# A change to a kernel

A Trainium2 kernel in raw Bass. Each change is traced through the code before it is run; then its result is given, and at the end why.

## The inputs

From the reference program:

~~~python
kernel_name = 'mk_adj_resnorm_d2_adj_r2_f76ee5'
~~~

The reference program's inputs, by name, type and shape:

~~~text
x: float32 [16, 512, 128]
adj: float32 [16, 512, 512]
nodemask: float32 [16, 512]
L0_gnn_weight: float32 [5, 128, 128]
L0_gnn_w_ih: float32 [384, 128]
L0_gnn_w_hh: float32 [384, 128]
L0_gnn_b_ih: float32 [384]
L0_gnn_b_hh: float32 [384]
L1_gnn_W1: float32 [5, 128, 256]
L1_gnn_b1: float32 [5, 256]
L1_gnn_W2: float32 [5, 256, 128]
L1_gnn_b2: float32 [5, 128]
L1_gnn_fusion_w: float32 [5]
~~~

## The kernel

This version passes the check below. Parts that the changes do not touch are left out, as marked.

~~~python
from contextlib import ExitStack
import concourse.bass as bass
from concourse import mybir
ALU = mybir.AluOpType
ACT = mybir.ActivationFunctionType
AX_X = mybir.AxisListType.X
F32 = mybir.dt.float32
F16 = mybir.dt.float16
U32 = mybir.dt.uint32
P = 128
B, N, D = 16, 512, 128
L = 5
NI = N // P
K = B * L
LAST = K - B
GROUPS = [list(range(25)), [0, 1, 2, 3, 4, 5, 6, 7, 8], [0, 9, 10, 11, 12, 13, 14],
          [6, 7, 8, 12, 13, 14], [3, 4, 5, 9, 10, 11]]
G = len(GROUPS)
HID = 256
NH = HID // P
Q = 4
S = P // Q
NC = B // Q
EPS = 1e-5
WARM_UP = 7
WSCALE = 1024.0
UNSCALE = 1.0 / WSCALE
MIDDLE = (14, 62)
SEGMENTS = [0, (1, 13), 13, MIDDLE, 62, 63, 64, 65, 66, 67, 68, 69, 70, (71, 79), 79]
assert (B, L) == (16, 5)
PARTS = [(0, 2), (2, 3), (3, 4)]
JOBS = G * len(PARTS)
PE_END = [("conv", 1), ("step", 80), ("conv", 2), ("step", 81)] + [("conv", t) for t in range(3, JOBS + 3)]
ACT_END = [("conv", 1), ("step", 80), ("conv", 2), ("conv", 3), ("conv", 4), ("conv", 5), ("block", 0), ("conv", 6),
# ... lines 35 to 37 left out
DVE_END = [("step", 80), ("step", 81), ("conv", 3), ("step", 82), ("conv", 4), ("step", 83)] + [
# ... lines 39 to 41 left out
    ("conv", t) for t in range(15, JOBS + 4)] + [("stats", 2), ("out", 2)]
def walk(eng, iteration, before=None):
    for seg in SEGMENTS:
        if isinstance(seg, int):
            if before and seg in before:
                before[seg]()
            iteration(seg, seg)
        else:
            with eng.Fori(seg[0], seg[1] - 3, 4) as k0:
                for j in range(4):
                    iteration(k0 + j, seg[0] + j)
def finish(order, iteration, **parts):
    for what, n in order:
        if what == "step":
            iteration(n, n)
        else:
            parts[what](n)
def job_of(j):
    return (j % G, *PARTS[j // G])
def members_of(g, flat):
    rows = S if max(GROUPS[g]) >= S // 2 else S // 2
    return flat.rearrange("p (x n) -> p x n", n=S)[:, :, 0:rows]
def graph_of(k):
    return k % B if isinstance(k, int) else (k & (B - 1))
def layer_of(k):
    return k // B if isinstance(k, int) else (k >> 4)
def half(k):
    return k // 2 if isinstance(k, int) else (k >> 1)
def quarter(k):
    return k // 4 if isinstance(k, int) else (k >> 2)
def runs_of(members):
    runs = []
    for m in members:
        if runs and runs[-1][-1] == m - 1:
            runs[-1].append(m)
        else:
            runs.append([m])
    return runs
def one(i):
    return slice(i, i + 1) if isinstance(i, int) else bass.ds(i, 1)
def graph_net_kernel(nc, x, adj, nodemask, weight, w_ih, w_hh, b_ih, b_hh, W1, b1, W2, b2, fusion_w, out):
    ctx = ExitStack()
    with ctx:
        def sb(name, shape, dt):
            return ctx.enter_context(nc.sbuf_tensor(name, shape, dt))
        def pb(name, shape):
            return ctx.enter_context(nc.psum_tensor(name, shape, F32))
        def sem(name):
            return ctx.enter_context(nc.semaphore(name))
        A16 = sb("A16", [P, B, NI, N], F16)
        HT = sb("HT", [P, B, 2, N], F16)
        H = sb("H", [P, B, N], F32)
        AS = sb("AS", [P, 2, NI, N], F32)
        XS = sb("XS", [P, 4, NI, D], F32)
        NAT = sb("NAT", [P, 2, 2, NI, D], F16)
        AG = sb("AG", [P, 2, 2, N], F16)
        HF = sb("HF", [P, 2, N], F32)
        Y = sb("Y", [P, 4, NI, D], F32)
        R = sb("R", [P, N], F32)
        Z = sb("Z", [P, N], F32)
        T = sb("T", [P, N], F32)
        NN = sb("NN", [P, N], F32)
        E = sb("E", [P, N], F32)
        WC = sb("WC", [P, L, 2, 3, D], F16)
        WH = sb("WH", [P, 2, 3, D], F16)
        BRZ = sb("BRZ", [P, 2], F32)
        BHN = sb("BHN", [P, 1], F32)
        IDF = sb("IDF", [P, P], F32)
        I32 = sb("I32", [P, S], F32)
        rows_m, rows_i, rows_h, rows_1 = 0, B * NI, B * NI + 3, B * NI + 6
        ROWS = sb("ROWS", [rows_1 + G * NH, P], F32)
        COLS = sb("COLS", [P, rows_1 + G * NH], F32)
        MASK = COLS[:, 0:rows_i].rearrange("p (b i) -> p b i", b=B)
        BI = COLS[:, rows_i:rows_h]
        BH = COLS[:, rows_h:rows_1]
        B1 = COLS[:, rows_1:].rearrange("p (g j) -> p g j", g=G)
        ST = sb("ST", [P, NI, 6], F32)
        MV = sb("MV", [P, 4 + len(PARTS), NI, 2], F32)
        VE = sb("VE", [P, 4 + len(PARTS), NI + 1], F32)
        RS = sb("RS", [P, 4 + len(PARTS), NI + 1], F32)
        NB = sb("NB", [P, 4, NI], F32)
        NHALF = sb("NHALF", [P, G * NC], F32)
        BD = sb("BD", [P, G, NC, Q, S], F32)
        X1 = sb("X1", [P, NC, D], F32)
        CM = sb("CM", [P, G, S], F32)
        CMT = sb("CMT", [P, G, S], F32)
        FW = sb("FW", [P, G], F32)
        FS = sb("FS", [P, 4], F32)
        MS = sb("MS", [P, G], F32)
        DEG = sb("DEG", [P, 3, G * NC], F32)
        DG = [DEG[:, i, :] for i in range(3)]
        scr = A16[:, B - 4:B, :, :].rearrange("p b i n -> p (b i n)").bitcast(F32)
        off = [0]
        def scratch(n):
            off[0] += n
            assert off[0] <= 4 * NI * N // 2
            return scr[:, off[0] - n:off[0]]
        WL = scratch(L * D).rearrange("p (l e) -> p l e", l=L)
        WLT = scratch(L * D).rearrange("p (l e) -> p l e", l=L)
        WI = scratch(3 * D).rearrange("p (g e) -> p g e", g=3)
        WHS = scratch(3 * D).rearrange("p (g e) -> p g e", g=3)
        WIT = scratch(3 * D)
        y_flat = Y[:, :, :, :].rearrange("p s i d -> p (s i d)")
        y_end = G * NC * S
        AM = y_flat[:, 0:y_end].rearrange("p (g c m) -> p g c m", g=G, c=NC)
        AT = y_flat[:, y_end:2 * y_end].rearrange("p (g c m) -> p g c m", g=G, c=NC)
        AB = y_flat[:, 2 * y_end:2 * y_end + NC * S].rearrange("p (c m) -> p c m", c=NC)
        AMF = y_flat[:, 0:y_end].rearrange("p (x m) -> p x m", m=S)
# ... lines 150 to 154 left out
        YM = as_flat[:, w_end:w_end + NI * D].rearrange("p (i d) -> p i d", i=NI)
        lateA = A16[:, :, :, :].rearrange("p b i n -> p (b i n)").bitcast(F32)
        YT = lateA[:, 0:G * N].rearrange("p (g n) -> p g n", g=G)
        H1 = lateA[:, G * N:3 * G * N].rearrange("p (g j n) -> p g j n", g=G, j=NH)
        S2 = lateA[:, 3 * G * N:4 * G * N].rearrange("p (g c e) -> p g c e", g=G, c=NC)
        U = lateA[:, 4 * G * N:(4 * G + 2) * N].rearrange("p (s c e) -> p s c e", s=2, c=NC)
        FU = lateA[:, (4 * G + 2) * N:(4 * G + 3) * N].rearrange("p (c e) -> p c e", c=NC)
        ZO = lateA[:, (4 * G + 3) * N:(4 * G + 4) * N].rearrange("p (c e) -> p c e", c=NC)
# ... lines 163 to 165 left out
        pIN = pb("pIN", [P, N])
# ... lines 167 to 169 left out
        MERGE = (pF, pAG, pR, pHN, pZ)
# ... lines 171 to 174 left out
        ld_r = sem("ld_r")
        ld_c = sem("ld_c")
        ld_f = sem("ld_f")
        ld_g = sem("ld_g")
# ... lines 179 to 189 left out
        chain = sem("chain")
        deg_v = sem("deg_v")
        BD_STEPS = 4 + Q
        bd_p = sem("bd_p")
        am_p = sem("am_p")
        nat_hi = sem("nat_hi")
        nat_lo = sem("nat_lo")
        a_cast = sem("a_cast")
        turn = [sem(f"turn{i}") for i in range(2)]
        hm = sem("hm")
        ag_mm = sem("ag_mm")
        ag_hi = sem("ag_hi")
        ag_lo = sem("ag_lo")
        r_mm = sem("r_mm")
        in_mm = sem("in_mm")
        z_mm = sem("z_mm")
        sig_r = sem("sig_r")
        sig_z = sem("sig_z")
        t_v = sem("t_v")
        u_v = sem("u_v")
        n_a = sem("n_a")
        d_v = sem("d_v")
        e_v = sem("e_v")
        h_v = sem("h_v")
        h_hi = sem("h_hi")
        h_lo = sem("h_lo")
        f_mm = sem("f_mm")
        f_ym = sem("f_ym")
        f_y = sem("f_y")
        f_st = sem("f_st")
        f_mv = sem("f_mv")
        f_var = sem("f_var")
        f_rs = sem("f_rs")
        f_nb = sem("f_nb")
# ... lines 224 to 239 left out
        def _(sp):
            def load_x(slot, b):
                sp.dma_start(XS[:, slot, :, :],
                             x[one(b), :, :].rearrange("b (i p) d -> p (b i) d", p=P)).then_inc(ld_x[slot], 16)
            def load_a(slot, b):
                sp.dma_start(AS[:, slot, :, :],
                             adj[one(b), :, :].rearrange("b (i p) n -> p (b i) n", p=P)).then_inc(ld_a[slot], 16)
            sp.dma_start(WI, w_ih.rearrange("(g c) d -> c g d", c=P)).then_inc(ld_w, 16)
            sp.dma_start(WHS, w_hh.rearrange("(g c) d -> c g d", c=P)).then_inc(ld_w, 16)
# ... lines 249 to 258 left out
            def transpose_x(b, s):
                sp.wait_ge(nat_lo, b + 1)
                sp.dma_start_transpose(HT[:, one(b), :, :].rearrange("p b h (i n) -> p (b h i) n", i=NI),
                                       NAT[:, s % 2, :, :, :].rearrange("p h i d -> p (h i d)"))\
                    .then_inc(turn[s % 2], 16)
            def transpose_h(k, s, b):
                sp.wait_ge(ag_mm, k - 1)
                sp.dma_start_transpose(NAT[:, s % 2, :, :, :].rearrange("p h i d -> p (h i) d"),
                                       HT[:, one(b), :, :].rearrange("p b h n -> p (b h n)"))\
                    .then_inc(turn[s % 2], 16)
            def next_a(k, s):
                sp.wait_ge(a_cast, k - 1)
                load_a(s % 2, k)
            def next_x(k, s):
                sp.wait_ge(nat_lo, k - 3)
                load_x(s % 4, k)
            def late_loads():
                for b in range(4):
                    sp.wait_ge(nat_lo, B - 3 + b)
                    load_x(b, b)
                for q in range(Q):
                    sp.dma_start(AB[S * q:S * q + S, :, :],
                                 adj.rearrange("(c q) n m -> q n c m", q=Q)[q, 0:S, :, 0:S]).then_inc(ld_c, 16)
                sp.wait_ge(a_cast, B)
                sp.dma_start(W1S, W1.rearrange("g d e -> d g e")).then_inc(ld_g, 16)
                sp.dma_start(W2S, W2.rearrange("g (j h) e -> h g j e", j=NH)).then_inc(ld_g, 16)
                sp.dma_start(B2S, b2.partition_broadcast(P)).then_inc(ld_g, 16)
            def store_y(b, slot):
                if isinstance(b, int) and b >= B - 2:
                    sp.wait_ge(f_dn, b - (B - 3))
                else:
                    sp.wait_ge(f_on, b + 1)
                sp.dma_start(out[one(b), S:P, :].rearrange("b p d -> p (b d)"),
                             Y[S:P, slot, 0, :]).then_inc(st_y[slot], 16)
                sp.dma_start(out[one(b), P:N, :].rearrange("b (i p) d -> p (b i) d", p=P),
                             Y[:, slot, 1:NI, :]).then_inc(st_y[slot], 16)
            def next_x_again(f, slot):
                sp.wait_ge(f_y, f + 1)
                load_x(slot, f + 4)
# ... lines 298 to 340 left out
            for slot in range(4):
                sp.wait_ge(st_y[slot], 32 * (B // 4))
            sp.wait_ge(st_z, 16 * NC)
        @block.gpsimd
        def _(pool):
            nc.gpsimd.memset(IDF[:, :], 0.0).then_inc(ident, 1)
            pool.wait_ge(ident, 1)
            nc.gpsimd.affine_select(out=IDF[:, :], in_=IDF[:, :], compare_op=ALU.not_equal, fill=1.0,
                                    base=0, pattern=[[-1, P]], channel_multiplier=1).then_inc(ident, 1)
            nc.gpsimd.memset(NHALF[:, :], -0.5)
            nc.gpsimd.memset(CM[:, :, :], 0.0).then_inc(masks0, 1)
            pool.wait_ge(masks0, 1)
            for g, members in enumerate(GROUPS):
                for run in runs_of(members):
                    last = nc.gpsimd.memset(CM[:, g, run[0]:run[-1] + 1], 1.0)
            last.then_inc(masks0, 1)
            def natural_lo(k, s):
                pool.wait_ge(nat_hi, k + 1)
                nc.gpsimd.tensor_tensor(NAT[:, s % 2, 1, :, :], XS[:, s % 4, :, :], NAT[:, s % 2, 0, :, :],
                                        ALU.subtract).then_inc(nat_lo, 1)
            def iteration(k, s):
                if LAST <= s - 1 < K - 1:
                    pool.wait_ge(n_a, k)
                    pool.wait_ge(h_v, k - 1)
                    nc.gpsimd.tensor_tensor(E[:, :], H[:, one(graph_of(k - 1)), :], NN[:, :],
                                            ALU.subtract).then_inc(d_v, 1)
                if s + 3 < B:
                    natural_lo(k + 3, s + 3)
                if s + 2 < B:
                    b = graph_of(k + 2)
                    pool.wait_ge(turn[s % 2], 16 * (half(k + 2) + 1))
                    nc.gpsimd.tensor_tensor(H[:, one(b), :], HT[:, one(b), 0, :], HT[:, one(b), 1, :],
                                            ALU.add).then_inc(hm, 1)
                if LAST <= s - 3 < K - 1:
                    f, slot = k - 3 - LAST, (s - 3) % 4
                    pool.wait_ge(f_ym, f + 1)
                    if s - 3 >= LAST + 4:
                        pool.wait_ge(st_y[slot], 32 * quarter(f))
                    pool.wait_ge(ld_x[slot], 16 * (B // 4) + 16 * (quarter(f) + 1))
                    nc.gpsimd.tensor_tensor(Y[:, slot, :, :], YM[:, :, :], XS[:, slot, :, :],
                                            ALU.add).then_inc(f_y, 1)
                if LAST <= s - 4 < K:
                    f, w = k - 4 - LAST, (s - 4) % 4
                    pool.wait_ge(f_var, f + 1)
                    nc.gpsimd.tensor_tensor(RS[:, w, :], VE[:, w, :], NHALF[:, 0:NI + 1], ALU.pow).then_inc(f_rs, 1)
            natural_lo(0, 0)
            natural_lo(1, 1)
            natural_lo(2, 2)
            for b in range(2):
                pool.wait_ge(turn[b], 16)
                nc.gpsimd.tensor_tensor(H[:, b, :], HT[:, b, 0, :], HT[:, b, 1, :], ALU.add).then_inc(hm, 1)
            def prepare_adjacency():
                g_ = nc.gpsimd
                n = [0]
                def link(ins):
                    n[0] += 1
                    ins.then_inc(bd_p, 1)
                    pool.wait_ge(bd_p, n[0])
                pool.wait_ge(ld_c, 16 * Q)
                for g in range(G):
                    last = g_.tensor_tensor(AM[:, g, :, :], AB[:, :, :],
                                            CM[:, g:g + 1, :].to_broadcast([P, NC, S]), ALU.mult)
                link(last)
                link(g_.tensor_tensor(AMF, AMF, I32[:, None, :].to_broadcast([P, G * NC, S]), ALU.add))
                g_.memset(BD[:, :, :, :, :].rearrange("p g c q s -> p (g c q s)"), 0.0).then_inc(am_p, 1)
                pool.wait_ge(deg_v, 1)
                link(g_.tensor_tensor(DG[1], DG[0], NHALF[:, :], ALU.pow))
                link(g_.tensor_tensor(DG[2], DG[2], DG[1], ALU.mult))
                g_.tensor_tensor(AMF, AMF, DG[2][:, :, None].to_broadcast([P, G * NC, S]), ALU.mult).then_inc(am_p, 1)
                pool.wait_ge(deg_v, 2)
                pool.wait_ge(am_p, 2)
                for q in range(Q):
                    rows = slice(S * q, S * q + S)
                    link(g_.tensor_tensor(BD[rows, :, :, q, :].rearrange("p g c s -> p (g c) s"),
                                            AT[rows, :, :, :].rearrange("p g c m -> p (g c) m"),
                                            DG[2][rows, :, None].to_broadcast([S, G * NC, S]), ALU.mult))
                assert n[0] == BD_STEPS
            walk(pool, iteration, {62: prepare_adjacency})
            for k in range(K, K + 4):
                iteration(k, k)
            for part, (c0, c1) in enumerate(PARTS):
                pool.wait_ge(z_v, 3 * part + 3)
                nc.gpsimd.tensor_tensor(RS[:, 4 + part, c0:c1], VE[:, 4 + part, c0:c1], NHALF[:, c0:c1],
                                        ALU.pow).then_inc(z_p, 1)
        @block.tensor
        def _(pe):
            mm = nc.tensor.matmul
            pe.wait_ge(ident, 2)
            for _ in range(WARM_UP):
                mm(pAG[:, 0:P], IDF[:, :], IDF[:, :], start=True, stop=True)
            pe.wait_ge(ld_w, 16 * 2)
            for g in range(3):
                nc.tensor.transpose(pR[:, g * D:(g + 1) * D], WI[:, g, :], IDF[:, :])
            last = None
            for g in range(3):
                last = nc.tensor.transpose(pZ[:, g * D:(g + 1) * D], WHS[:, g, :], IDF[:, :])
            last.then_inc(prep_t, 1)
            pe.wait_ge(ld_l, 16)
            for l in range(4):
                nc.tensor.transpose(pIN[:, l * D:(l + 1) * D], WL[:, l, :], IDF[:, :])
            nc.tensor.transpose(pHN[:, 0:D], WL[:, 4, :], IDF[:, :]).then_inc(prep_t, 1)
            def aggregate(k, s):
                b = graph_of(k)
                if s < B - 1:
                    pe.wait_ge(nat_lo, k + 1)
                    pe.wait_ge(a_cast, k + 1)
                else:
                    if s == B - 1:
                        pe.wait_ge(nat_lo, B)
# ... lines 450 to 453 left out
                for h in range(2):
                    for i in range(NI):
                        last = mm(pA2[:, s % 2, :], NAT[:, s % 2, h, i, :], A16[:, one(b), i, :],
                                  start=(h == 0 and i == 0), stop=(h == 1 and i == NI - 1))
                last.then_inc(ag_mm, 1)
            def split_product(bank, w_hi, w_lo, v_hi, v_lo, start, stop):
                mm(bank[:, :], w_hi, v_hi, start=start, stop=False)
                mm(bank[:, :], w_hi, v_lo, start=False, stop=False)
                return mm(bank[:, :], w_lo, v_hi, start=False, stop=stop)
            def gates(k, s, between):
                b = graph_of(k)
                l = layer_of(k) if MIDDLE[0] <= s < MIDDLE[1] else s // B
                ht = [HT[:, one(b), h, :] for h in range(2)]
                pe.wait_ge(turn[s % 2], 16 * (half(k) + 1))
                if s == 0:
# ... lines 469 to 475 left out
                if s > 0:
                    pe.wait_ge(sig_z, k)
                split_product(pZ, WH[:, 0, 1, :], WH[:, 1, 1, :], ht[0], ht[1], True, False)
                between()
                ag = [AG[:, s % 2, h, :] for h in range(2)]
                def wc(h, g):
                    if isinstance(l, int):
                        return WC[:, l, h, g, :]
                    return WC[:, one(l), h, g, :].rearrange("p l d -> p (l d)")
                pe.wait_ge(ag_lo, k + 1)
                split_product(pR, wc(0, 0), wc(1, 0), ag[0], ag[1], False, True).then_inc(r_mm, 1)
                if s > 0:
                    pe.wait_ge(u_v, k)
                split_product(pIN, wc(0, 2), wc(1, 2), ag[0], ag[1], True, True).then_inc(in_mm, 1)
                split_product(pZ, wc(0, 1), wc(1, 1), ag[0], ag[1], False, True).then_inc(z_mm, 1)
            def back(k, s):
                pe.wait_ge(h_v, k + 1)
                if s > LAST:
                    pe.wait_ge(f_ym, k - LAST)
                for i in range(NI):
                    last = nc.tensor.transpose(pF[:, i * P:(i + 1) * P], HF[:, s % 2, i * P:(i + 1) * P], IDF[:, :])
                last.then_inc(f_mm, 1)
            def iteration(k, s):
                if s + 1 < K:
                    aggregate(k + 1, s + 1)
                if s < K:
                    gates(k, s, lambda: back(k - 2, s - 2) if s - 2 >= LAST else None)
                elif s - 2 < K:
                    back(k - 2, s - 2)
            pe.wait_ge(prep_v, 1)
            for l in range(L):
                if l == 3:
                    pe.wait_ge(prep_v, 2)
                mm(MERGE[l][:, 0:3 * D], WLT[:, l, :], WIT, start=True, stop=True).then_inc(prep_t, 1)
            aggregate(0, 0)
            pe.wait_ge(ld_r, 16 * 4)
            rows = ROWS.shape[0]
            nc.tensor.transpose(pIN[:, 0:rows], ROWS[:, :], IDF[0:rows, 0:rows]).then_inc(prep_t, 1)
            banks_s, banks_d = (pHN, pIN), (pA2[:, 0, :], pA2[:, 1, :])
            def conv_a(j):
                g, c0, c1 = job_of(j)
                if j == 0:
                    pe.wait_ge(ld_g, 48)
                    pe.wait_ge(bd_p, BD_STEPS)
                if g == 0:
                    pe.wait_ge(f_nb, Q * c1)
                if j >= 1:
                    pe.wait_ge(c_ae, j)
                for c in range(c0, c1):
                    last = mm(members_of(g, pAG[:, c * P:(c + 1) * P]), X1[:, c, :],
                              members_of(g, BD[:, g, c, :, :].rearrange("p q n -> p (q n)")),
                              start=True, stop=True)
                last.then_inc(c_a, 1)
            def conv_b(j):
                g, c0, c1 = job_of(j)
                pe.wait_ge(c_ae, j + 1)
                for h, bank in enumerate((pR, pZ)):
                    if j == 0:
                        pe.wait_ge((sig_r, sig_z)[h], K)
                    if j >= 1:
                        pe.wait_ge(c_be, NH * (j - 1) + h + 1)
                    mm(members_of(g, bank[:, c0 * P:c1 * P]), W1S[:, g, h * P:(h + 1) * P],
                       members_of(g, YT[:, g, c0 * P:c1 * P]), start=True, stop=True).then_inc(c_b, 1)
            def conv_s(j):
                g, c0, c1 = job_of(j)
                pe.wait_ge(c_be, NH * (j + 1))
                if j == 0:
                    pe.wait_ge(u_v, K)
                if j >= 2:
                    pe.wait_ge(c_se, j - 1)
# ... lines 546 to 551 left out
            def conv_d(j):
                g, c0, c1 = job_of(j)
                pe.wait_ge(c_se, j + 1)
                if j >= 2:
                    pe.wait_ge(c_u, j - 1)
                bank = banks_d[j % 2]
                for c in range(c0, c1):
                    last = mm(bank[:, c * P:(c + 1) * P], BD[:, g, c, :, :].rearrange("p q n -> p (q n)"),
                              S2[:, g, c, :], start=True, stop=True)
                last.then_inc(c_d, 1)
            def conv_turn(t):
                for fn, lag in ((conv_b, 1), (conv_a, 0), (conv_s, 2), (conv_d, 3)):
                    if 0 <= t - lag < JOBS:
                        fn(t - lag)
# ... lines 566 to 568 left out
        def _(act):
            def natural_hi(k, s):
                act.wait_ge(ld_x[s % 4], 16 * (quarter(k) + 1))
                if s >= 2:
                    act.wait_ge(ag_mm, k - 1)
                    act.wait_ge(turn[s % 2], 16 * half(k))
                nc.scalar.activation(NAT[:, s % 2, 0, :, :], XS[:, s % 4, :, :], ACT.Copy).then_inc(nat_hi, 1)
            def aggregated_hi(k, s):
                act.wait_ge(ag_mm, k + 1)
                if s >= 2:
                    act.wait_ge(z_mm, k - 1)
                nc.scalar.activation(AG[:, s % 2, 0, :], pA2[:, s % 2, :], ACT.Copy).then_inc(ag_hi, 1)
            def state_hi(k, s):
                act.wait_ge(h_v, k + 1)
                b = graph_of(k)
                nc.scalar.activation(HT[:, one(b), 0, :], H[:, one(b), :], ACT.Copy).then_inc(h_hi, 1)
            def normalise(k, s, blocks=range(NI)):
                if 0 in blocks:
                    act.wait_ge(f_nb, k - LAST + 1)
                w = s % 4
                for i in blocks:
                    last = nc.scalar.activation(Y[:, w, i, :], Y[:, w, i, :], ACT.Identity,
                                                bias=NB[:, w, i:i + 1], scale=RS[:, w, i:i + 1])
                if NI - 1 in blocks:
                    last.then_inc(f_on, 1)
            def iteration(k, s):
                if s + 1 < K:
                    aggregated_hi(k + 1, s + 1)
                if s + 3 < B:
                    natural_hi(k + 3, s + 3)
                if LAST <= s - 5 < K:
                    normalise(k - 5, s - 5)
                if s < K:
                    act.wait_ge(r_mm, k + 1)
                    if s > 0:
                        act.wait_ge(t_v, k)
                    nc.scalar.activation(R[:, :], pR[:, :], ACT.Sigmoid, bias=BRZ[:, 0:1], scale=UNSCALE)\
                        .then_inc(sig_r, 1)
                if s < K:
                    if 0 <= s - 1 < LAST:
                        state_hi(k - 1, s - 1)
                    act.wait_ge(z_mm, k + 1)
                    if s > 0:
                        act.wait_ge(e_v, k)
                    nc.scalar.activation(Z[:, :], pZ[:, :], ACT.Sigmoid, bias=BRZ[:, 1:2], scale=UNSCALE)\
                        .then_inc(sig_z, 1)
                    act.wait_ge(u_v, k + 1)
                    if s > 0:
                        act.wait_ge(h_v, k)
                    nc.scalar.activation(NN[:, :], T[:, :], ACT.Tanh, bias=BI[:, 2:3], scale=UNSCALE)\
                        .then_inc(n_a, 1)
            act.dma_start(FW[:, :], fusion_w.partition_broadcast(P)).then_inc(ld_f, 16)
            for b in range(2):
                act.dma_start(XS[:, b, :, :], x[b, :, :].rearrange("(i p) d -> p i d", p=P)).then_inc(ld_x[b], 16)
            act.wait_ge(fw_max, 1)
            nc.scalar.activation(FW[:, :], FW[:, :], ACT.Exp, bias=FS[:, 0:1], scale=1.0).then_inc(prep_a, 1)
            natural_hi(0, 0)
            natural_hi(1, 1)
            act.wait_ge(prep_t, 1)
            nc.scalar.activation(WH[:, 0, :, :].rearrange("p g d -> p (g d)"), pZ[:, 0:3 * D], ACT.Copy,
                                 scale=WSCALE).then_inc(w_hi, 1)
            for l in range(L):
                act.wait_ge(prep_t, 3 + l)
                nc.scalar.activation(WC[:, l, 0, :, :].rearrange("p g d -> p (g d)"), MERGE[l][:, 0:3 * D],
                                     ACT.Copy, scale=WSCALE).then_inc(w_hi, 1)
            aggregated_hi(0, 0)
            natural_hi(2, 2)
            act.wait_ge(cols_v, 1)
            def conv_turn(t):
                if 0 <= t - 1 < JOBS:
                    j = t - 1
                    g, c0, c1 = job_of(j)
                    for h, bank in enumerate((pR, pZ)):
                        act.wait_ge(c_b, NH * j + h + 1)
                        nc.scalar.activation(members_of(g, H1[:, g, h, c0 * P:c1 * P]),
                                             members_of(g, bank[:, c0 * P:c1 * P]), ACT.Relu,
                                             bias=B1[:, g, h:h + 1]).then_inc(c_be, 1)
                if 0 <= t < JOBS:
                    g, c0, c1 = job_of(t)
                    act.wait_ge(c_a, t + 1)
                    nc.scalar.activation(members_of(g, YT[:, g, c0 * P:c1 * P]),
                                         members_of(g, pAG[:, c0 * P:c1 * P]), ACT.Copy).then_inc(c_ae, 1)
                if 0 <= t - 2 < JOBS:
                    j = t - 2
                    g, c0, c1 = job_of(j)
                    act.wait_ge(c_s, j + 1)
                    nc.scalar.activation(S2[:, g, c0:c1, :].rearrange("p c e -> p (c e)"),
                                         (pHN, pIN)[j % 2][:, c0 * P:c1 * P], ACT.Copy).then_inc(c_se, 1)
            def block_of(n):
                k = K - 4 + n // NI
                normalise(k, k, [n % NI])
# ... lines 660 to 662 left out
        def _(dve):
            v = nc.vector
            links = [0]
            def link(ins):
                links[0] += 1
                ins.then_inc(chain, 1)
                dve.wait_ge(chain, links[0])
            def cast_adjacency(k, s):
                dve.wait_ge(ld_a[s % 2], 16 * (half(k) + 1))
                v.tensor_scalar(A16[:, one(graph_of(k)), :, :].rearrange("p b i n -> p (b i n)"),
                                AS[:, s % 2, :, :].rearrange("p i n -> p (i n)"), 0.0, None,
                                ALU.not_equal).then_inc(a_cast, 1)
            def aggregated_lo(k, s):
                dve.wait_ge(ag_hi, k + 1)
                v.tensor_tensor(AG[:, s % 2, 1, :], pA2[:, s % 2, :], AG[:, s % 2, 0, :],
                                ALU.subtract).then_inc(ag_lo, 1)
            dve.wait_ge(ld_f, 16)
            link(v.tensor_reduce(FS[:, 1:2], FW[:, :], AX_X, ALU.max))
            v.tensor_scalar(FS[:, 0:1], FS[:, 1:2], -1.0, None, ALU.mult).then_inc(fw_max, 1)
            dve.wait_ge(prep_a, 1)
            link(v.tensor_reduce(FS[:, 2:3], FW[:, :], AX_X, ALU.add))
# ... lines 684 to 687 left out
            dve.wait_ge(prep_t, 2)
            v.tensor_copy(WLT[:, 0:4, :].rearrange("p l d -> p (l d)"), pIN[:, :]).then_inc(prep_v, 1)
            v.tensor_copy(WLT[:, 4, :], pHN[:, 0:D])
            def split_lo(dst_hi, dst_lo, bank):
                src = bank[:, 0:3 * D].rearrange("p (g d) -> p g d", g=3)
                return v.scalar_tensor_tensor(out=dst_lo, in0=src, scalar=WSCALE, in1=dst_hi,
                                              op0=ALU.mult, op1=ALU.subtract)
# ... lines 695 to 703 left out
            dve.wait_ge(prep_t, 3 + L)
            link(v.tensor_copy(COLS[:, :], pIN[:, 0:COLS.shape[1]]))
            v.tensor_tensor(BRZ[:, :], BI[:, 0:2], BH[:, 0:2], ALU.add)
            v.tensor_scalar(BHN[:, :], BH[:, 2:3], WSCALE, None, ALU.mult).then_inc(cols_v, 1)
            aggregated_lo(0, 0)
            cast_adjacency(2, 2)
            for q in range(Q):
                v.tensor_copy(I32[S * q:S * q + S, :], IDF[S * q:S * q + S, S * q:S * q + S])
            def residual_stats(k, s):
                if LAST <= s - 3 < K:
                    f = k - 3 - LAST
                    dve.wait_ge(f_y, f + 1)
                    for i in range(NI):
                        last = v.bn_stats(ST[:, i, :], Y[:, (s - 3) % 4, i, :])
                    last.then_inc(f_st, 1)
            def layer_norm_scale(k, s):
                if LAST <= s - 4 < K:
                    f, w, n = k - 4 - LAST, (s - 4) % 4, (s - 4) % 4
                    dve.wait_ge(f_rs, f + 1)
                    v.scalar_tensor_tensor(out=NB[:, w, :], in0=MV[:, w, :, 0], scalar=-1.0, in1=RS[:, w, 0:NI],
                                           op0=ALU.mult, op1=ALU.mult)
                    v.tensor_scalar(X1[S * n:S * n + S, one(quarter(f)), :], Y[0:S, n, 0:1, :],
                                    MV[0:S, w, 0, 0:1], RS[0:S, w, NI:NI + 1],
                                    ALU.subtract, ALU.mult).then_inc(f_nb, 1)
            def iteration(k, s):
                if 0 <= s - 1 < K:
                    j, b = k - 1, graph_of(k - 1)
                    h_in = H[:, one(b), :]
                    h_out = H[:, one(b), :] if s - 1 < LAST else HF[:, (s - 1) % 2, :]
                    if s - 1 < LAST or s - 1 == K - 1:
                        dve.wait_ge(n_a, j + 1)
                    if s < B - 1:
                        dve.wait_ge(hm, B if s == B - 2 else j + 1)
                    if s - 1 < LAST or s - 1 == K - 1:
                        v.tensor_tensor(E[:, :], h_in, NN[:, :], ALU.subtract).then_inc(d_v, 1)
                if s + 1 < K:
                    aggregated_lo(k + 1, s + 1)
                if 0 <= s - 1 < K:
                    dve.wait_ge(d_v, j + 1)
                    dve.wait_ge(sig_z, j + 1)
                    v.tensor_tensor(E[:, :], E[:, :], Z[:, :], ALU.mult).then_inc(e_v, 1)
                if 0 <= s - 1 < K:
                    dve.wait_ge(e_v, j + 1)
                    if s - 1 >= LAST + 2:
                        dve.wait_ge(f_mm, j - LAST - 1)
                    v.tensor_tensor(h_out, E[:, :], NN[:, :], ALU.add).then_inc(h_v, 1)
                if s < K:
                    residual_stats(k, s)
                if s < K:
                    dve.wait_ge(sig_r, k + 1)
                    if s > 0:
                        dve.wait_ge(n_a, k)
                    v.scalar_tensor_tensor(out=T[:, :], in0=pHN[:, :], scalar=BHN[:, 0:1], in1=R[:, :],
                                           op0=ALU.add, op1=ALU.mult).then_inc(t_v, 1)
                if s < K:
                    dve.wait_ge(t_v, k + 1)
                    dve.wait_ge(in_mm, k + 1)
                    v.tensor_tensor(T[:, :], pIN[:, :], T[:, :], ALU.add).then_inc(u_v, 1)
                if 0 <= s - 1 < LAST:
                    b = graph_of(k - 1)
                    dve.wait_ge(h_hi, k)
                    v.tensor_tensor(HT[:, one(b), 1, :], H[:, one(b), :], HT[:, one(b), 0, :],
                                    ALU.subtract).then_inc(h_lo, 1)
                if LAST <= s - 2 < K:
                    f = k - 2 - LAST
# ... lines 769 to 771 left out
                    v.tensor_tensor(YM[:, :, :], pF[:, :].rearrange("p (i d) -> p i d", i=NI),
                                    MASK[:, one(f), :].rearrange("p b i -> p i b").to_broadcast([P, NI, D]),
                                    ALU.mult).then_inc(f_ym, 1)
                if s - 2 == K - 1:
                    slot = (s - 2) % 4
# ... lines 777 to 779 left out
                    dve.wait_ge(st_y[slot], 32 * (B // 4 - 1))
                    v.tensor_tensor(Y[:, slot, :, :], YM[:, :, :], XS[:, slot, :, :], ALU.add).then_inc(f_y, 1)
                if s >= K:
                    residual_stats(k, s)
# ... lines 784 to 789 left out
                if LAST <= s - 3 < K:
# ... lines 791 to 795 left out
                    v.tensor_scalar(VE[:, w, 0:NI], MV[:, w, :, 1], 1.0 + EPS, EPS * EPS, ALU.mult, ALU.add)
                    v.tensor_scalar(VE[:, w, NI:NI + 1], MV[:, w, 0:1, 1], EPS, None, ALU.add).then_inc(f_var, 1)
                if s >= K:
                    layer_norm_scale(k, s)
            def sum_degrees():
                dve.wait_ge(am_p, 1)
                link(v.tensor_reduce(DG[0], AMF, AX_X, ALU.add))
                link(v.tensor_scalar(DG[2], DG[0], 0.0, None, ALU.is_equal))
                v.tensor_tensor(DG[0], DG[0], DG[2], ALU.add)
                link(v.tensor_scalar(DG[1], DG[2], -1.0, 1.0, ALU.mult, ALU.add))
                v.tensor_copy(DG[2], DG[1]).then_inc(deg_v, 1)
            def transpose_adjacency():
                dve.wait_ge(am_p, 2)
                v.transpose(AT.rearrange("p g c m -> p (g c m)").bitcast(U32),
                            AM.rearrange("p g c m -> p (g c m)").bitcast(U32)).then_inc(deg_v, 1)
                link(v.transpose(CMT[:, :, :].bitcast(U32).rearrange("p g s -> p (g s)"),
                                 CM[:, :, :].bitcast(U32).rearrange("p g s -> p (g s)")))
                link(v.tensor_tensor(MS[:, :], FW[:, :], CMT[:, :, 0], ALU.mult))
            def scale_biases():
                dve.wait_ge(ld_g, 48)
                for g in range(G):
                    last = v.tensor_scalar(B2S[:, g, :], B2S[:, g, :], MS[:, g:g + 1], None, ALU.mult)
                link(last)
            def conv_turn(t):
                if 0 <= t - 3 < JOBS:
# ... lines 821 to 825 left out
                    v.scalar_tensor_tensor(out=U[:, j % 2, c0:c1, :],
                                           in0=pA2[:, j % 2, c0 * P:c1 * P].rearrange("p (c e) -> p c e", e=D),
                                           scalar=MS[:, g:g + 1],
                                           in1=B2S[:, g:g + 1, :].to_broadcast([P, c1 - c0, D]),
                                           op0=ALU.mult, op1=ALU.add).then_inc(c_u, 1)
                if 0 <= t - 4 < JOBS:
                    j = t - 4
# ... lines 833 to 837 left out
                    v.scalar_tensor_tensor(out=fused, in0=U[:, j % 2, c0:c1, :], scalar=0.0,
                                           in1=X1[:, c0:c1, :] if g == 0 else fused,
                                           op0=ALU.max, op1=ALU.add).then_inc(c_f, 1)
            def normalise(k):
                w = k % 4
                for i in range(NI):
                    last = v.tensor_scalar(Y[:, w, i, :], Y[:, w, i, :], MV[:, w, i, 0:1], RS[:, w, i:i + 1],
                                           ALU.subtract, ALU.mult)
                last.then_inc(f_dn, 1)
            def stats_of(part):
                c0, c1 = PARTS[part]
                dve.wait_ge(c_f, G * (part + 1))
                for c in range(c0, c1):
                    last = v.bn_stats(ST[:, c, :], FU[:, c, :])
                last.then_inc(z_v, 1)
                dve.wait_ge(z_v, 3 * part + 1)
                for c in range(c0, c1):
                    last = v.bn_aggr(MV[:, 4 + part, c, :], ST[:, c, :])
                last.then_inc(z_v, 1)
                dve.wait_ge(z_v, 3 * part + 2)
                v.tensor_scalar(VE[:, 4 + part, c0:c1], MV[:, 4 + part, c0:c1, 1], EPS, None, ALU.add).then_inc(z_v, 1)
            def out_of(part):
                c0, c1 = PARTS[part]
                dve.wait_ge(z_p, part + 1)
                for c in range(c0, c1):
                    last = v.tensor_scalar(ZO[:, c, :], FU[:, c, :], MV[:, 4 + part, c, 0:1], RS[:, 4 + part, c:c + 1],
                                           ALU.subtract, ALU.mult)
                last.then_inc(z_o, 1)
            walk(dve, iteration, {63: sum_degrees, 64: transpose_adjacency, 65: scale_biases})
            finish(DVE_END, iteration, conv=conv_turn, normalise=normalise, stats=stats_of,
                   out=out_of)
_INS = ['x', 'adj', 'nodemask', 'L0_gnn_weight', 'L0_gnn_w_ih', 'L0_gnn_w_hh', 'L0_gnn_b_ih', 'L0_gnn_b_hh',
        'L1_gnn_W1', 'L1_gnn_b1', 'L1_gnn_W2', 'L1_gnn_b2', 'L1_gnn_fusion_w']
def kernel(**inputs):
    import numpy as _np
    import concourse.bacc as _bacc
    from concourse.bass_utils import run_bass_kernel_spmd as _run
    nc = _bacc.Bacc("TRN2", target_bir_lowering=False, num_devices=1)
    arrays, args = {}, []
    for name in _INS:
        a = _np.ascontiguousarray(inputs[name])
        arrays[f"in_{name}_dram"] = a
        args.append(nc.dram_tensor(f"in_{name}_dram", a.shape, mybir.dt.from_np(a.dtype), kind="ExternalInput").ap())
    args.append(nc.dram_tensor("out_dram", (B, N, D), F32, kind="ExternalOutput").ap())
# ... lines 882 to 885 left out
~~~

## The check

Each version is built for the chip and then run in the instruction-level simulator with its race detector on. The run must end, and the outputs must be finite and agree with the reference within bounds. A version can fail by a data race, a semaphore race, a deadlock, NaN or inf, wrong values, a read of memory that it has not written, or a refusal by the build. The simulator fills memory that was never written with NaN and refuses most reads of bytes that still belong to an earlier tile.

## Change 1, to the kernel above

~~~diff
--- before.py
+++ after.py
@@ -100,8 +100,7 @@
         R = sb("R", [P, N], F32)
         Z = sb("Z", [P, N], F32)
         T = sb("T", [P, N], F32)
-        NN = sb("NN", [P, N], F32)
-        E = sb("E", [P, N], F32)
+        ZH = sb("ZH", [P, N], F32)
         WC = sb("WC", [P, L, 2, 3, D], F16)
         WH = sb("WH", [P, 2, 3, D], F16)
         BRZ = sb("BRZ", [P, 2], F32)
@@ -208,7 +207,7 @@
         t_v = sem("t_v")
         u_v = sem("u_v")
         n_a = sem("n_a")
-        d_v = sem("d_v")
+        zh_p = sem("zh_p")
         e_v = sem("e_v")
         h_v = sem("h_v")
         h_hi = sem("h_hi")
@@ -359,13 +358,16 @@
                 nc.gpsimd.tensor_tensor(NAT[:, s % 2, 1, :, :], XS[:, s % 4, :, :], NAT[:, s % 2, 0, :, :],
                                         ALU.subtract).then_inc(nat_lo, 1)
             def iteration(k, s):
-                if LAST <= s - 1 < K - 1:
-                    pool.wait_ge(n_a, k)
-                    pool.wait_ge(h_v, k - 1)
-                    nc.gpsimd.tensor_tensor(E[:, :], H[:, one(graph_of(k - 1)), :], NN[:, :],
-                                            ALU.subtract).then_inc(d_v, 1)
                 if s + 3 < B:
                     natural_lo(k + 3, s + 3)
+                if s < K:
+                    if s < B:
+                        pool.wait_ge(hm, k + 1)
+                    if s > 0:
+                        pool.wait_ge(h_v, k)
+                    pool.wait_ge(sig_z, k + 1)
+                    nc.gpsimd.tensor_tensor(ZH[:, :], Z[:, :], H[:, one(graph_of(k)), :],
+                                            ALU.mult).then_inc(zh_p, 1)
                 if s + 2 < B:
                     b = graph_of(k + 2)
                     pool.wait_ge(turn[s % 2], 16 * (half(k + 2) + 1))
@@ -415,7 +417,10 @@
                                             AT[rows, :, :, :].rearrange("p g c m -> p (g c) m"),
                                             DG[2][rows, :, None].to_broadcast([S, G * NC, S]), ALU.mult))
                 assert n[0] == BD_STEPS
-            walk(pool, iteration, {62: prepare_adjacency})
+            for k in range(K):
+                if k == 62:
+                    prepare_adjacency()
+                iteration(k, k)
             for k in range(K, K + 4):
                 iteration(k, k)
             for part, (c0, c1) in enumerate(PARTS):
@@ -485,7 +490,7 @@
                 pe.wait_ge(ag_lo, k + 1)
                 split_product(pR, wc(0, 0), wc(1, 0), ag[0], ag[1], False, True).then_inc(r_mm, 1)
                 if s > 0:
-                    pe.wait_ge(u_v, k)
+                    pe.wait_ge(h_v, k)
                 split_product(pIN, wc(0, 2), wc(1, 2), ag[0], ag[1], True, True).then_inc(in_mm, 1)
                 split_product(pZ, wc(0, 1), wc(1, 1), ag[0], ag[1], False, True).then_inc(z_mm, 1)
             def back(k, s):
@@ -609,13 +614,12 @@
                         state_hi(k - 1, s - 1)
                     act.wait_ge(z_mm, k + 1)
                     if s > 0:
+                        act.wait_ge(zh_p, k)
                         act.wait_ge(e_v, k)
                     nc.scalar.activation(Z[:, :], pZ[:, :], ACT.Sigmoid, bias=BRZ[:, 1:2], scale=UNSCALE)\
                         .then_inc(sig_z, 1)
                     act.wait_ge(u_v, k + 1)
-                    if s > 0:
-                        act.wait_ge(h_v, k)
-                    nc.scalar.activation(NN[:, :], T[:, :], ACT.Tanh, bias=BI[:, 2:3], scale=UNSCALE)\
+                    nc.scalar.activation(pIN[:, :], T[:, :], ACT.Tanh, bias=BI[:, 2:3], scale=UNSCALE)\
                         .then_inc(n_a, 1)
             act.dma_start(FW[:, :], fusion_w.partition_broadcast(P)).then_inc(ld_f, 16)
             for b in range(2):
@@ -728,25 +732,18 @@
             def iteration(k, s):
                 if 0 <= s - 1 < K:
                     j, b = k - 1, graph_of(k - 1)
-                    h_in = H[:, one(b), :]
                     h_out = H[:, one(b), :] if s - 1 < LAST else HF[:, (s - 1) % 2, :]
-                    if s - 1 < LAST or s - 1 == K - 1:
-                        dve.wait_ge(n_a, j + 1)
-                    if s < B - 1:
-                        dve.wait_ge(hm, B if s == B - 2 else j + 1)
-                    if s - 1 < LAST or s - 1 == K - 1:
-                        v.tensor_tensor(E[:, :], h_in, NN[:, :], ALU.subtract).then_inc(d_v, 1)
+                    dve.wait_ge(n_a, j + 1)
+                    v.scalar_tensor_tensor(out=pIN[:, :], in0=Z[:, :], scalar=1.0, in1=pIN[:, :],
+                                           op0=ALU.subtract, op1=ALU.mult).then_inc(e_v, 1)
                 if s + 1 < K:
                     aggregated_lo(k + 1, s + 1)
                 if 0 <= s - 1 < K:
-                    dve.wait_ge(d_v, j + 1)
-                    dve.wait_ge(sig_z, j + 1)
-                    v.tensor_tensor(E[:, :], E[:, :], Z[:, :], ALU.mult).then_inc(e_v, 1)
-                if 0 <= s - 1 < K:
                     dve.wait_ge(e_v, j + 1)
+                    dve.wait_ge(zh_p, j + 1)
                     if s - 1 >= LAST + 2:
                         dve.wait_ge(f_mm, j - LAST - 1)
-                    v.tensor_tensor(h_out, E[:, :], NN[:, :], ALU.add).then_inc(h_v, 1)
+                    v.tensor_tensor(h_out, ZH[:, :], pIN[:, :], ALU.subtract).then_inc(h_v, 1)
                 if s < K:
                     residual_stats(k, s)
                 if s < K:
~~~

### Trace

1. The hunks, in order.
   - Buffers: `NN` and `E` go, `ZH` [P, 512] F32 comes (SBUF shrinks by 2 KiB per partition).
   - Semaphores: `d_v` goes, `zh_p` comes.
   - Pool `iteration`: the last-layer subtract goes. A product `ZH = Z * H[graph k]` is added for every s < K, waiting on `hm`, `h_v` and `sig_z`.
   - Pool driver: `walk` becomes a Python loop, with `prepare_adjacency()` before `iteration(62, 62)`.
   - PE `gates`: the wait before the pIN product changes from `u_v` k to `h_v` k.
   - ACT: Z sigmoid also waits `zh_p` k; Tanh writes pIN instead of NN and loses its `h_v` wait.
   - DVE `iteration`: pIN becomes (Z - 1) * pIN (`e_v`), then `h_out` = ZH - pIN (`h_v`). Its `hm`, `d_v` and `sig_z` waits go.

2. Arithmetic. The first op gives (Z - 1) * n, and ZH minus that is Z*h + (1 - Z)*n, the GRU update. The formula is the same as E*Z + NN with E = h - n.

3. Operand legality. The pool product reads Z and H and writes ZH, all SBUF, so GpSimd stays out of PSUM. Tanh writes fp32 to PSUM, a 4-byte dtype. Each new DVE op has exactly one PSUM tensor input, pIN, and one SBUF input; the Trainium skill's PSUM page allows at most one. pIN is 512 fp32, one bank.

4. Does anything collide on pIN? For trip k: PE writes, `in_mm` k+1; DVE reads it for T, `u_v` k+1; ACT waits `act.wait_ge(u_v, k + 1)` and writes, `n_a` k+1; DVE in trip k+1 waits `n_a` j+1 with j = k, rewrites, `e_v`; then waits `e_v` j+1, reads, `h_v` k+1. PE's next write waits `pe.wait_ge(h_v, k)` with k advanced by one, the same value. Each access is chained to the one before. Engine writes leave `has_written` alone, but the next product has start True and overwrites. No collision.

5. At the tail, `conv_s(1)` writes pIN as `banks_s[1]`; some of its lines are left out. It is called at `conv_turn(3)`, which in `PE_END` follows step 81. Step 81 runs `back(79)`, whose `pe.wait_ge(h_v, k + 1)` needs `h_v` 80, the last DVE read of pIN. The new lifetime is covered there.

6. Z and ZH. DVE reads Z after `n_a` only. Z's sigmoid precedes Tanh on ACT, whose queue the skill calls strict FIFO, so the question is only whether finishing follows that order; the queued `sig_z` is not awaited on DVE. The same reliance is needed by `normalise`, where one `f_on` covers four activations in the version that passed. Rewriting Z waits `zh_p` k and `e_v` k, covering both readers. ZH is rewritten after `h_v` k, the DVE read of trip k-1, and read after `zh_p` j+1. For k = 0 no `h_v` wait is needed.

7. H and the lost `hm` waits. Pool starts trip k having issued k+2 `hm` increments, and `hm` k+1 is awaited through s = 15, where it needs 16. DVE's write of H[j] waits `zh_p` j+1, which follows that pool wait. HT readers are ordered by the same chain. This closes.

8. Early trips for progress. Trip 0: `natural_lo(3)` needs `nat_hi` 4, issued by ACT in trip 0 ahead of its sigmoids; ZH(0) then needs `sig_z` 1, also ACT trip 0. Trip 1: DVE needs `zh_p` 1, from pool trip 0; pool needs `h_v` 1, from DVE trip 1. A middle trip, k = 30: pool needs `h_v` 30 and `sig_z` 31; DVE reaches `h_v` 30 with `zh_p` 30, from pool trip 29. `sig_z` 31 needs `z_mm` 31, which needs `h_v` 30. No cycle here.

9. Trip 62 on pool. Previously pool had no work for the recurrence between its layer-0 work and s - 1 = 64, so `prepare_adjacency` could block for several DVE trips. Can it still? Its waits: `ld_c`; `pool.wait_ge(deg_v, 1)`; then `pool.wait_ge(deg_v, 2)` with `am_p` 2; then the four BD products. Only after all of that does `iteration(62, 62)` issue ZH(62), the increment taking `zh_p` from 62 to 63.

10. Who raises `deg_v`? On DVE, `{63: sum_degrees, 64: transpose_adjacency, 65: scale_biases}`. In `walk`, 63 and 64 are integer segments, and `before[seg]()` runs just ahead of that trip. `sum_degrees` increments once, at its final `tensor_copy`; `transpose_adjacency` increments the second time, at `v.transpose(AT...)`. So `deg_v` reaches 1 ahead of DVE trip 63 and 2 only after trip 63 has been issued in full.

11. Running it. DVE trip 62 needs `zh_p` 62, from pool trip 61, and completes; its T ops need `sig_r` 63 and `in_mm` 63, neither depending on ZH(62). `sum_degrees` then gets `am_p` 1 from pool and gives `deg_v` 1. Pool goes on to the DG products, `am_p` 2, and stops at `pool.wait_ge(deg_v, 2)`. DVE trip 63 has j = 62: `n_a` 63 arrives, `e_v` 63 is issued, then `dve.wait_ge(zh_p, j + 1)` demands 63. `zh_p` stands at 62, since ZH(62) sits behind the pool's wait on the same queue.

12. Can something else break this? `transpose_adjacency` stands behind trip 63 in DVE program order, and no other printed line increments `deg_v` or `zh_p`. The waits hold each other: pool needs DVE before trip 64, DVE trip 63 needs pool past `prepare_adjacency`. ACT then stalls at `zh_p` 63 for Z(63), and PE at `h_v` 63. It does not depend on timing.

13. Weighing. The PSUM reuse, Z and ZH hand-offs and operands close on the printed lines. The `deg_v` 2 / `zh_p` 63 cycle is certain on every schedule and comes before any last-layer work. The forecast is a hang at DVE trip 63 with pool inside `prepare_adjacency`.

Verdict before the run: it deadlocks (chance of passing: 3 in 100).

### Result

The version deadlocked.

~~~text
DeadlockException: Deadlock detected!
simulate(): machine quiescent with 19 timeline(s) still parked — deadlock:
  Core 0: DVE waits for PL, PL waits for DVE.
  The program has branches, so an instruction said to be still to come may never run.
  Core 0: DVE is stuck at I-4076 (TensorTensor, kernel.py:746): zh_p (Sem147) is 62 and must be >= 63. PL I-794 (TensorTensor, kernel.py:369) would add 1, but comes 6 instructions after I-783, where PL is stuck; 17 more instructions would add to it.
  Core 0: PL is stuck at I-783 (EventSemaphore, just before kernel.py:416): deg_v (Sem127) is 1 and must be >
~~~

## Trying a fix

Step 11 found it: `zh_p` 62 against 63 is DVE's wait, `deg_v` 1 is PL's, whose required count is cut off. The repair issues ZH(62) ahead of `pool.wait_ge(deg_v, 2)`; placing it there keeps the products, unrolled driver and adjacency arithmetic.

~~~diff
--- before.py
+++ after.py
@@ -410,4 +410,5 @@
                 link(g_.tensor_tensor(DG[2], DG[2], DG[1], ALU.mult))
                 g_.tensor_tensor(AMF, AMF, DG[2][:, :, None].to_broadcast([P, G * NC, S]), ALU.mult).then_inc(am_p, 1)
+                iteration(62, 62)
                 pool.wait_ge(deg_v, 2)
                 pool.wait_ge(am_p, 2)
@@ -421,5 +422,6 @@
                 if k == 62:
                     prepare_adjacency()
-                iteration(k, k)
+                else:
+                    iteration(k, k)
             for k in range(K, K + 4):
                 iteration(k, k)
~~~

ZH(62) needs `h_v` 62 and `sig_z` 63, neither behind `deg_v` 2. DVE trip 63 then completes without ZH(63), and `transpose_adjacency` frees the pool. `zh_p` still ends at 80 and `bd_p` at 8. The BD products finish before pool trip 67 reuses Y. The remaining risk is a later fault hidden by the deadlock, in the last-layer waits or the PSUM reuse; on the printed lines both close. Chance of passing: 86 in 100.

The patched version passed the check.

The run confirms that ZH(62), issued ahead of `pool.wait_ge(deg_v, 2)`, lets every engine finish, that the values agree, and that the deadlock hid no fault the check can find; the patched version was not run on a chip. It cures the fault. ZH(63) still queues behind the wait for `transpose_adjacency` and behind the BD products. Moving that second half ahead of `iteration(63, 63)` would give the same order without naming trip 62 twice.

## Why change 1 failed

Each queue meets its waits in program order, so a setup routine that blocks on another engine also holds back all work queued behind it. The message shows it: the instruction that would raise `zh_p` comes 6 instructions after the one where PL is stuck. In the passing kernel the recurrence, once Pool's layer-0 work (`hm`) was done, needed Pool again through `d_v` only from the last layer on. A chip would hang too: the Trainium skill's hang page lists unsatisfiable semaphore waits as a cause.

The trace in hindsight. Steps 9 to 11 decided it.

Step 7, "having issued k+2 `hm` increments", fails at k = 15: the count is 16, not 17; the wait for 16 still passes.

Step 12, "ACT then stalls at `zh_p` 63 for Z(63)", is false: `state_hi(62)` stands earlier in ACT trip 63 and waits for `h_v` 63.

Step 13, "comes before any last-layer work", is false: DVE passed `aggregated_lo(64)`, which needs `ag_hi` 65, before stopping.

Step 5 leaned on a partly hidden `conv_s`. The PSUM reuse and the `sig_z` reliance of steps 4 to 6 remain in the patched version, whose pass settles them for the simulator only.

To carry over. When per-trip work of a recurrence moves onto an engine that also runs a blocking setup routine, check each wait in that routine against the trip in which the other engine supplies it, and whether that trip needs the work queued behind the routine.
